# A change to a kernel

A Trainium2 kernel in Tile for eight cores. Each change is traced through the code before it is run; then its result is given, and at the end why.

## The inputs

From the reference program:

~~~python
kernel_name = 'mk_macaron_d1_jaxref_r8_a60bdd'
~~~

The reference program's inputs, by name, type and shape, before any split over the cores:

~~~text
L0_attn_x: bfloat16 [1, 2048, 128]
L0_attn_wq: bfloat16 [128, 128]
L0_attn_w_down: bfloat16 [128, 64]
L0_attn_wk_up: bfloat16 [64, 128]
L0_attn_wv_up: bfloat16 [64, 128]
L0_attn_wo: bfloat16 [128, 128]
L0_ffn_in_proj_w: bfloat16 [384, 128]
L0_ffn_in_proj_b: bfloat16 [384]
L0_ffn_out_proj_w: bfloat16 [128, 128]
L0_ffn_out_proj_b: bfloat16 [128]
L0_ffn_ln1_g: bfloat16 [128]
L0_ffn_ln1_b: bfloat16 [128]
L0_ffn_ln2_g: bfloat16 [128]
L0_ffn_ln2_b: bfloat16 [128]
L0_ffn_wg: bfloat16 [128, 8]
L0_ffn_w1: bfloat16 [8, 128, 512]
L0_ffn_b1: bfloat16 [8, 512]
L0_ffn_w2: bfloat16 [8, 512, 128]
L0_ffn_b2: bfloat16 [8, 128]
~~~

## The kernel

This version passes the check below.

~~~python
import numpy as np
import ml_dtypes
import concourse.bass as bass
from concourse import mybir
from contextlib import ExitStack
BF = mybir.dt.bfloat16
F32 = mybir.dt.float32
U32 = mybir.dt.uint32
ALU = mybir.AluOpType
AF = mybir.ActivationFunctionType
ALL = [list(range(8))]
CORES = ("core_a", "core_b", "hbm")
SCALE = float(1.0 / np.sqrt(np.float32(8.0)))
def input_shard_spec():
    return {
        "L0_ffn_w1": (CORES, None, None),
        "L0_ffn_w2": (CORES, None, None),
        "L0_ffn_b1": (CORES, None),
        "L0_ffn_b2": (CORES, None),
    }
def _shared_table():
    p = np.arange(128)
    ident = np.eye(128)
    center = np.eye(128) - 1.0 / 128
    both = []
    for j in (p % 4, p // 2 % 4):
        both.append(((j[:, None] == j[None]) & (p[:, None] < p[None])).astype(float))
        both.append((j[:, None] == np.arange(4)[None]).astype(float))
    perm = np.zeros((128, 128))
    perm[p, p // 8 * 8 + p % 4 * 2 + p // 4 % 2] = 1
    head = (p[:, None] // 8 % 8 == np.arange(8)[None]).astype(float)
    iota = np.tile(np.arange(8.0), (128, 1))
    return np.concatenate([ident, center, both[0], both[2], perm, both[1], both[3], head, iota], 1).astype(np.float32)
def _core_table():
    p = np.arange(128)
    inv = 1.0 / 10000.0 ** (np.arange(0, 8, 2, dtype=np.float32) / 8)
    freq = inv[(p % 8) // 2]
    out = np.zeros((8, 128, 896), np.float32)
    for c in range(8):
        for a in range(2):
            tok = ((4 * a + p % 4) * 256 + 32 * c + p // 4).astype(np.float32)
            ang = (tok[None] * freq[:, None]).astype(np.float32)
            out[c, :, a * 256 : a * 256 + 128] = np.cos(ang)
            out[c, :, a * 256 + 128 : a * 256 + 256] = np.sin(ang)
        out[c, 0, 512:640] = np.where(p // 16 > c, -30000.0, 0.0)
        out[c, 64, 512:640] = out[c, 0, 512:640]
        for f, jj in enumerate((p % 4, p // 2 % 4)):
            for r in range(8):
                for j in range(4):
                    out[c, r * 4 + j, 640 + 128 * f : 768 + 128 * f] = (j < jj) | ((j == jj) & (r < c))
    return out
def kernel(tc, ins, outs):
    nc = tc.nc
    I = {k.replace("L0_ffn_", "").replace("L0_attn_", "a_"): v for k, v in ins.items()}
    out = outs[0]
    bf = ml_dtypes.bfloat16
    shared_d = nc.inline_tensor(_shared_table().astype(bf), name="shared_tab")
    core_d = nc.inline_tensor(_core_table().astype(bf), name="core_tab")
    E = mybir.EngineType
    with ExitStack() as es:
        es.enter_context(tc.manual_schedule(engines={E.PE, E.Activation, E.DVE, E.Pool}))
        wp = es.enter_context(tc.sbuf_pool(name="wp", bufs=1))
        sp = es.enter_context(tc.sbuf_pool(name="sp", bufs=2))
        pp = es.enter_context(tc.sbuf_pool(name="pp", bufs=10))
        psS = es.enter_context(tc.psum_pool(name="psS", bufs=3))
        psA = es.enter_context(tc.psum_pool(name="psA", bufs=1))
        psM = es.enter_context(tc.psum_pool(name="psM", bufs=1))
        def W(shape, dt=BF, name=None):
            return wp.tile(shape, dt, name=name)
        def M(dt=F32, wide=True):
            n = 512 if dt == F32 else 1024
            if wide:
                return psS.tile([128, 2 * n], dt, name="S", tag="S")
            return psM.tile([128, n], dt, name="m", tag="m")
        sh = W([128, 664], BF, "sh")
        nc.scalar.dma_start(out=sh[:], in_=shared_d[:, :])
        ident, center, perm = sh[:, 0:128], sh[:, 128:256], sh[:, 512:640]
        before = sh[:, 256:384], sh[:, 384:512]
        page = sh[:, 640:644], sh[:, 644:648]
        head, iota = sh[:, 648:656], sh[:, 656:664]
        wv_s, ow_s = W([128, 128], BF, "wv_s"), W([128, 128], BF, "ow_s")
        nc.scalar.dma_start(out=ow_s[:], in_=I["out_proj_w"][:, :])
        nc.scalar.dma_start(out=wv_s[:], in_=I["in_proj_w"][256:384, :])
        w1_s, w2_s = W([128, 512], BF, "w1_s"), W([128, 4, 128], BF, "w2_s")
        nc.scalar.preload_act_table_set("natural_log_exp_and_others")
        pid = nc.sync.partition_id()
        xv = I["a_x"][0].rearrange("(a j r i) d -> r a i j d", a=2, r=8, i=32)
        x_in = []
        for a in range(2):
            t = W([128, 128], BF, f"x{a}")
            nc.sync.dma_start(out=t[:], in_=xv[bass.ds(pid, 1), a])
            x_in.append(t)
        nc.sync.dma_start(out=w1_s[:], in_=I["w1"][0])
        nc.sync.dma_start(out=w2_s[:], in_=I["w2"][0].rearrange("(f p) k -> p f k", p=128))
        ct = W([128, 896], BF, "ct")
        nc.sync.dma_start(out=ct[:], in_=core_d[bass.ds(pid, 1)].rearrange("o p f -> (o p) f"))
        maskK, prior = ct[:, 512:640], (ct[:, 640:768], ct[:, 768:896])
        rowsO, rowsG, rowsB = (W([128, 128], BF, "rows" + n) for n in "OGB")
        for t in (rowsO, rowsG, rowsB):
            nc.vector.memset(t[:], 0.0)
        nc.gpsimd.dma_start(out=rowsO[0:1, :], in_=I["in_proj_b"][256:384].unsqueeze(0))
        nc.gpsimd.dma_start(out=rowsO[1:2, :], in_=I["out_proj_b"][:].unsqueeze(0))
        nc.gpsimd.dma_start(out=rowsG[0:1, :], in_=I["ln1_g"][:].unsqueeze(0))
        nc.gpsimd.dma_start(out=rowsG[1:2, :], in_=I["ln1_b"][:].unsqueeze(0))
        nc.gpsimd.dma_start(out=rowsB[0:4, :], in_=I["b1"][0].rearrange("(f p) -> f p", p=128))
        nc.gpsimd.dma_start(out=rowsB[4:5, :], in_=I["b2"][:, :])
        nc.gpsimd.dma_start(out=rowsB[5:6, :], in_=I["ln2_g"][:].unsqueeze(0))
        nc.gpsimd.dma_start(out=rowsB[6:7, :], in_=I["ln2_b"][:].unsqueeze(0))
        eps = W([128, 1], F32, "eps")
        nc.vector.memset(eps[:], 1e-5)
        mhalf = W([128, 1], F32, "mhalf")
        nc.vector.memset(mhalf[:], -0.5)
        warm_s = W([128, 512], BF, "warm_s")
        nc.vector.memset(warm_s[:], 0.0)
        ones = W([128, 128], BF, "ones")
        nc.vector.memset(ones[:], 1.0)
        onesH = W([128, 4, 32], BF, "onesH")
        nc.vector.memset(onesH[:], 0.0)
        for hh in range(4):
            nc.vector.memset(onesH[:, hh, 8 * hh : 8 * hh + 8], 1.0)
        wg_s = W([128, 8], BF, "wg_s")
        nc.sync.dma_start(out=wg_s[:], in_=I["wg"][:, :])
        wq_s, wd_s = W([128, 128], BF, "wq_s"), W([128, 64], BF, "wd_s")
        wkv_s, wo_s = W([64, 2, 128], BF, "wkv_s"), W([128, 128], BF, "wo_s")
        nc.sync.dma_start(out=wd_s[:], in_=I["a_w_down"][:, :])
        nc.sync.dma_start(out=wkv_s[:, 0, :], in_=I["a_wk_up"][:, :])
        nc.sync.dma_start(out=wkv_s[:, 1, :], in_=I["a_wv_up"][:, :])
        nc.sync.dma_start(out=wq_s[:], in_=I["a_wq"][:, :])
        nc.sync.dma_start(out=wo_s[:], in_=I["a_wo"][:, :])
        W12all = W([128, 8, 128], BF, "W12all")
        b12all = W([128, 128], BF, "b12all")
        Call = [[W([128, 8], BF, f"C{f}{a}") for a in range(2)] for f in range(2)]
        Kall = [W([128, 8, 128], BF, f"K{a}") for a in range(2)]
        Vall = [W([128, 8, 128], BF, f"V{a}") for a in range(2)]
        Fall = [W([64, 8, 2, 128], BF, f"F{a}") for a in range(2)]
        nc.gpsimd.memset(b12all[:].bitcast(F32), 0.0)
        for f in range(2):
            for a in range(2):
                nc.vector.memset(Call[f][a][:], 0.0)
        ohT = [[W([128, 128], BF, f"ohT{f}{a}") for a in range(2)] for f in range(2)]
        for f in range(2):
            for a in range(2):
                nc.gpsimd.memset(ohT[f][a][:].bitcast(F32), 0.0)
        shared_outs = [W12all, b12all, *Call[0], *Call[1], *Kall, *Vall, *Fall]
        cc = es.enter_context(
            tc.collective(replica_groups=ALL, shared_outs=[t[:] for t in shared_outs], sems=12)
        )
        sem_of = {id(t): cc.sems[n] for n, t in enumerate(shared_outs)}
        def gather(dst, src, pattern, to=None, **kw):
            s = sem_of[id(dst)]
            inc = 0
            for t, f in zip(to or [dst[:]], src if isinstance(src, list) else [src]):
                inc += cc.remote_dma_broadcast_einops(t, f, remote_sem=s, repeat=pattern, **kw)
            cc.wait_inc(s, inc, acquire=[dst[:]])
        Qf = [W([128, 2, 4, 128], BF, f"Qf{a}") for a in range(2)]
        Vp = [W([128, 8, 4, 4, 32], BF, f"Vp{a}") for a in range(2)]
        for n in range(3):
            nc.vector.memset(Vp[0][:, 2 * n : 2 * n + 2], 0.0)
        nc.gpsimd.memset(Vp[1][:].rearrange("p x g h c -> p (x g h c)").bitcast(F32), 0.0)
        ident32 = W([128, 128], F32, "ident32")
        nc.vector.tensor_copy(ident32[:], ident)
        center32 = W([128, 128], F32, "center32")
        nc.vector.tensor_copy(center32[:], center)
        perm32 = W([128, 128], F32, "perm32")
        nc.gpsimd.tensor_copy(perm32[:], perm)
        head32 = W([128, 8], F32, "head32")
        nc.gpsimd.tensor_copy(head32[:], head)
        iota32 = W([128, 8], U32, "iota32")
        nc.vector.tensor_copy(iota32[:], iota)
        owT = W([128, 128], BF, "owT")
        M1 = W([128, 128], F32, "M1")
        cols = W([128, 2], F32, "cols")
        biasbc = W([128, 128], F32, "biasbc")
        g1c, b1c = cols[:, 0:1], cols[:, 1:2]
        def row(rows, n):
            return ident[:, n : n + 1].to_broadcast([128, 128]), rows[:]
        wg32 = W([128, 8], F32, "wg32")
        w12, b12 = W([128, 128], BF, "w12"), W([1, 128], BF, "b12")
        rep = W([128, 4, 128], F32, "rep")
        g1b, b1b, g2h, b2h = (rep[:, n, :] for n in range(4))
        wqk = W([128, 4, 128], BF, "wqk")
        wvv = W([128, 128], BF, "wvv")
        def fold():
            owT_p = M(BF)
            nc.tensor.transpose(owT_p[:, 0:128], ow_s[:], ident)
            nc.vector.tensor_copy(owT[:], owT_p[:, 0:128])
            wf_p = M()
            nc.tensor.matmul(wf_p[:, 0:128], wv_s[:], owT[:], start=True, stop=True)
            G = W([128, 128], F32, "G")
            nc.vector.tensor_tensor(G[:], wf_p[:, 0:128], ident32[:], op=ALU.add)
            nc.vector.memset(Vp[0][:, 6:8], 0.0)
            yield
            M1_p = M()
            nc.tensor.matmul(M1_p[:, 0:128], center32[:], G[:], start=True, stop=True)
            nc.vector.tensor_copy(M1[:], M1_p[:, 0:128])
            yield
            rowsO_p = M(BF)
            nc.tensor.transpose(rowsO_p[:, 0:128], rowsO[:], ident)
            bvb = W([128, 1], BF, "bvb")
            nc.scalar.copy(bvb[:], rowsO_p[:, 0:1])
            bias_p = M()
            nc.tensor.matmul(bias_p[:, 0:128], bvb[:].to_broadcast([128, 128]), owT[:], start=True, stop=False)
            nc.tensor.matmul(bias_p[:, 0:128], *row(rowsO, 1), start=False, stop=True)
            nc.scalar.copy(biasbc[:], bias_p[:, 0:128])
            yield
        def setup():
            w1T_p = M(BF)
            for f in range(4):
                nc.tensor.transpose(w1T_p[:, f * 128 : f * 128 + 128], w1_s[:, f * 128 : f * 128 + 128], ident)
            w1T = W([128, 512], BF, "w1T")
            nc.scalar.copy(w1T[:], w1T_p[:, 0:512])
            yield
            w12_p = M()
            for f in range(4):
                nc.tensor.matmul(w12_p[:, 0:128], w1T[:, f * 128 : f * 128 + 128], w2_s[:, f, :], start=f == 0, stop=f == 3)
            nc.scalar.copy(w12[:], w12_p[:, 0:128])
            gather(W12all, w12[:], "R p f -> S p R f")
            rowsG_p = M(BF)
            nc.tensor.transpose(rowsG_p[:, 0:128], rowsG[:], ident)
            nc.scalar.copy(cols[:], rowsG_p[:, 0:2])
            nc.scalar.copy(wg32[:], wg_s[:])
            yield
            colB_p = M(BF)
            nc.tensor.transpose(colB_p[:, 0:128], rowsB[:], ident)
            colsb = W([128, 4], BF, "colsb")
            nc.scalar.copy(colsb[:], colB_p[:, 0:4])
            rep_p = M()
            for n, src in enumerate((row(rowsG, 0), row(rowsG, 1), row(rowsB, 5), row(rowsB, 6))):
                nc.tensor.matmul(rep_p[:, n * 128 : n * 128 + 128], *src, start=True, stop=True)
            b12_p = M()
            for f in range(4):
                nc.tensor.matmul(b12_p[0:1, 0:128], colsb[:, f : f + 1], w2_s[:, f, :], start=f == 0, stop=False)
            nc.tensor.matmul(b12_p[0:1, 0:128], ident[:, 4:5], rowsB[:], start=False, stop=True)
            yield
            nc.scalar.copy(b12[:], b12_p[0:1, 0:128])
            gather(b12all, b12[:], "R p f -> S (R p) f", to=[b12all[0:8]])
            nc.scalar.copy(rep[:, 0:2, :].rearrange("p a b -> p (a b)"), rep_p[:, 0:256])
            nc.scalar.mul(rep[:, 2:4, :].rearrange("p a b -> p (a b)"), rep_p[:, 256:512], 0.5)
            yield
            wdT_p = M(BF)
            nc.tensor.transpose(wdT_p[0:64, 0:128], wd_s[:], ident)
            wdT = W([64, 128], BF, "wdT")
            nc.scalar.copy(wdT[:], wdT_p[0:64, 0:128])
            wkv_p = M()
            nc.tensor.matmul(wkv_p[:, 0:256], wdT[:], wkv_s[:].rearrange("p a b -> p (a b)"), start=True, stop=True)
            nc.scalar.copy(wvv[:], wkv_p[:, 128:256])
            nc.scalar.copy(wqk[:, 0, :], wkv_p[:, 0:128])
            nc.scalar.copy(wqk[:, 2, :], wq_s[:])
            yield
            for w in (0, 2):
                pair = lambda n: wqk[:, n, :].rearrange("p (m two) -> p m two", two=2)
                nc.scalar.mul(pair(w + 1)[:, :, 0], pair(w)[:, :, 1], -1.0)
                nc.scalar.copy(pair(w + 1)[:, :, 1], pair(w)[:, :, 0])
            yield
        def moments(src, nm):
            s6 = sp.tile([128, 6], F32, name="s6")
            nc.vector.bn_stats(s6[:], src)
            mv = sp.tile([128, 2], F32, name="mv" + nm)
            nc.vector.bn_aggr(mv[:], s6[:])
            return mv
        def rsqrt(mv, nm, pool):
            r = sp.tile([128, 1], F32, name="r" + nm)
            if pool:
                nc.gpsimd.tensor_tensor(r[:], mv[:, 1:2], eps[:], op=ALU.add)
                nc.gpsimd.tensor_tensor(r[:], r[:], mhalf[:], op=ALU.pow)
            else:
                nc.scalar.activation(r[:], mv[:, 1:2], AF.Ln, bias=eps[:])
                nc.scalar.activation(r[:], r[:], AF.Exp, scale=-0.5)
            return r[:]
        def ffn(f, a, xin, idn, dst, shadow, pool):
            def m(dt=F32):
                return M(dt, wide=not shadow)
            def rstd(mv, nm, bit):
                return rsqrt(mv, nm, pool & bit)
            def copy(o, i):
                if shadow and f:
                    nc.vector.tensor_copy(o, i)
                else:
                    nc.scalar.copy(o, i)
            xT_p = m(BF if idn is ident else F32)
            nc.tensor.transpose(xT_p[:, 0:128], xin, idn)
            xT = sp.tile([128, 128], F32, name="xT")
            copy(xT[:], xT_p[:, 0:128])
            mv0 = moments(xin, "0")
            yield
            r0 = rstd(mv0, "0", 1)
            yield
            z = m()
            nc.tensor.matmul(z[:, 0:128], xT[:], M1[:], start=True, stop=True)
            yield
            u = sp.tile([128, 128], F32, name="u")
            nc.vector.scalar_tensor_tensor(u[:], z[:, 0:128], r0, biasbc[:], op0=ALU.mult, op1=ALU.add)
            mv1 = moments(u[:], "1")
            m1 = mv1[:, 0:1]
            yield
            r1 = rstd(mv1, "1", 1)
            yield
            n1 = sp.tile([128, 128], F32, name="n1")
            nc.vector.tensor_scalar(n1[:], u[:], m1, r1, op0=ALU.subtract, op1=ALU.mult)
            yield
            nT_p = m()
            nc.tensor.transpose(nT_p[:, 0:128], n1[:], ident32[:])
            yield
            yT = sp.tile([128, 128], F32, name="yT")
            nc.vector.tensor_scalar(yT[:], nT_p[:, 0:128], g1c, b1c, op0=ALU.mult, op1=ALU.add)
            yield
            lg = m()
            nc.tensor.matmul(lg[:, 0:8], yT[:], wg32[:], start=True, stop=True)
            yTb = sp.tile([128, 128], BF, name="yTb")
            (nc.vector.tensor_copy if shadow else nc.scalar.copy)(yTb[:], yT[:])
            yield
            wideP = not shadow
            def experts(h, P):
                nc.tensor.matmul(P, yTb[:], W12all[:, 4 * h : 4 * h + 4, :].rearrange("p e k -> p (e k)"), start=True, stop=True)
            if wideP:
                P = [psS.tile([128, 8, 128], F32, name="S", tag="S") for h in range(2)]
                for h in range(2):
                    experts(h, P[h][:, 0:4, :].rearrange("p e k -> p (e k)"))
                yield
            mx = sp.tile([128, 8], F32, name="mx")
            nc.vector.max(mx[:], lg[:, 0:8])
            ix = sp.tile([128, 8], U32, name="ix")
            nc.vector.max_index(ix[:], mx[:], lg[:, 0:8])
            oh = sp.tile([128, 8], BF, name="oh")
            nc.vector.tensor_tensor(oh[:], iota32[:], ix[:, 0:1].to_broadcast([128, 8]), op=ALU.is_equal)
            nmx = sp.tile([128, 1], F32, name="nmx")
            nc.vector.tensor_scalar(nmx[:], mx[:, 0:1], -1.0, None, op0=ALU.mult)
            lgs = lg[:, 0:8]
            if shadow:
                lgs = sp.tile([128, 8], F32, name="lgs")
                nc.vector.tensor_copy(lgs[:], lg[:, 0:8])
                lgs = lgs[:]
            if not shadow:
                oh32 = sp.tile([128, 8], F32, name="oh32")
                nc.vector.tensor_tensor(oh32[:], iota32[:], ix[:, 0:1].to_broadcast([128, 8]), op=ALU.is_equal)
            yield
            ex = sp.tile([128, 8], F32, name="ex")
            es_ = sp.tile([128, 1], F32, name="es_")
            nc.scalar.activation(ex[:], lgs, AF.Exp, bias=nmx[:], accum_out=es_[:])
            cnt = M(wide=False)
            nc.tensor.matmul(cnt[0:4, 0:8], page[f], oh[:], start=True, stop=True)
            cs = sp.tile([4, 8], BF, name="cs")
            nc.vector.tensor_copy(cs[:], cnt[0:4, 0:8])
            gather(Call[f][a], cs[:], "R p f -> S (R p) f", to=[Call[f][a][0:32]])
            ohT_p = M(wide=False)
            nc.tensor.matmul(ohT_p[0:8, 0:128], oh[:], ident, start=True, stop=True)
            yield
            (nc.vector.tensor_copy if shadow else nc.scalar.copy)(ohT[f][a][0:8, :], ohT_p[0:8, 0:128])
            y1 = sp.tile([128, 128], F32, name="y1")
            nc.gpsimd.tensor_tensor(y1[:], n1[:], g1b, op=ALU.mult)
            nc.gpsimd.tensor_tensor(y1[:], y1[:], b1b, op=ALU.add)
            xb = sp.tile([128, 128], F32, name="xb")
            nc.gpsimd.tensor_tensor(xb[:], xin, b2h, op=ALU.add)
            gate = sp.tile([128, 1], F32, name="gate")
            nc.vector.reciprocal(gate[:], es_[:])
            yield
            pm = [sp.tile([128, 4, 128], BF, name=f"pm{h}") for h in range(2)]
            def chosen(h, P):
                nc.vector.tensor_tensor(
                    pm[h][:], P, oh[:, 4 * h : 4 * h + 4].unsqueeze(2).to_broadcast([128, 4, 128]), op=ALU.mult
                )
            if not shadow:
                for e in range(4):
                    nc.scalar.mul(pm[1][:, e, :], P[1][:, e, :], oh32[:, 4 + e : 5 + e])
                chosen(0, P[0][:, 0:4, :])
                yield
            else:
                for h in range(2):
                    P = m()
                    experts(h, P[:, 0:512])
                    yield
                    chosen(h, P[:, 0:512].rearrange("p (e k) -> p e k", e=4))
                    yield
            osel_p = m()
            for e in range(8):
                nc.tensor.matmul(osel_p[:, 0:128], ident, pm[e // 4][:, e % 4, :], start=e == 0, stop=False)
            nc.tensor.matmul(osel_p[:, 0:128], ohT[f][a][:], b12all[:], start=False, stop=True)
            yield
            if shadow:
                osel = sp.tile([128, 128], F32, name="osel")
                nc.vector.tensor_copy(osel[:], osel_p[:, 0:128])
                osel = osel[:]
            else:
                osel = osel_p[:, 0:128]
            yield
            loc = M(wide=False)
            nc.tensor.matmul(loc[:, 0:8], before[f], oh[:], start=True, stop=False)
            if a == 1:
                nc.tensor.matmul(loc[:, 0:8], ones[:], Call[f][0][:], start=False, stop=False)
            nc.tensor.matmul(loc[:, 0:8], prior[f], Call[f][a][:], start=False, stop=True)
            yield
            kj = sp.tile([128, 8], F32, name="kj")
            keep = sp.tile([128, 1], F32, name="keep")
            nc.vector.scalar_tensor_tensor(kj[:], loc[:, 0:8], 256.0, oh[:], op0=ALU.is_lt, op1=ALU.mult, accum_out=keep[:])
            gk = sp.tile([128, 1], F32, name="gk")
            nc.vector.tensor_tensor(gk[:], keep[:], gate[:], op=ALU.mult)
            u2 = sp.tile([128, 128], F32, name="u2")
            nc.vector.scalar_tensor_tensor(u2[:], osel, gk[:], y1[:], op0=ALU.mult, op1=ALU.add)
            mv2 = moments(u2[:], "2")
            m2 = mv2[:, 0:1]
            yield
            r2 = rstd(mv2, "2", 2)
            t = sp.tile([128, 128], F32, name="t")
            nc.vector.scalar_tensor_tensor(t[:], u2[:], m2, g2h, op0=ALU.subtract, op1=ALU.mult)
            yield
            nc.vector.scalar_tensor_tensor(dst, t[:], r2, xb[:], op0=ALU.mult, op1=ALU.add)
            yield
        x1 = [W([128, 128], F32, f"x1{a}") for a in range(2)]
        x2 = [W([128, 128], F32, f"x2{a}") for a in range(2)]
        y3 = [W([128, 128], BF, f"y3{a}") for a in range(2)]
        def qkv(a, shadow):
            def m(dt=F32):
                return M(dt, wide=not shadow)
            mv3 = moments(x1[a][:], "3")
            m3 = mv3[:, 0:1]
            yield
            r3 = rsqrt(mv3, "3", shadow)
            yield
            xn = sp.tile([128, 128], BF, name="xn")
            nc.vector.tensor_scalar(xn[:], x1[a][:], m3, r3, op0=ALU.subtract, op1=ALU.mult)
            yield
            xT_p = m(BF)
            nc.tensor.transpose(xT_p[:, 0:128], xn[:], ident)
            yield
            xnT = sp.tile([128, 128], BF, name="xnT")
            nc.vector.tensor_copy(xnT[:], xT_p[:, 0:128])
            yield
            k_p, q_p = m(), None if shadow else m()
            if shadow:
                q_p = k_p[:, 256:512]
            for w in range(4):
                dst = k_p[:, w * 128 : w * 128 + 128] if w < 2 else q_p[:, w * 128 - 256 : w * 128 - 128]
                nc.tensor.matmul(dst, wqk[:, w, :], xnT[:], start=True, stop=True)
            v_p = None
            if not shadow:
                v_p = m()
                nc.tensor.matmul(v_p[:, 0:128], xnT[:], wvv[:], start=True, stop=True)
            yield
            cs_ = ct[:, a * 256 : a * 256 + 256]
            abk = sp.tile([128, 256], F32, name="abk")
            nc.vector.tensor_tensor(abk[:], k_p[:, 0:256], cs_, op=ALU.mult)
            kx = sp.tile([128, 128], BF, name="kx")
            nc.vector.tensor_tensor(kx[:], abk[:, 0:128], abk[:, 128:256], op=ALU.add)
            gather(Kall[a], kx[:], "R p t -> S p R t")
            abq = sp.tile([128, 256], F32, name="abq")
            nc.vector.tensor_tensor(abq[:], q_p[:, 0:256], cs_, op=ALU.mult)
            qx = sp.tile([128, 4, 32], BF, name="qx")
            perm = lambda ap: ap.rearrange("p (i j) -> p j i", j=4)
            nc.vector.tensor_tensor(qx[:], perm(abq[:, 0:128]), perm(abq[:, 128:256]), op=ALU.add)
            yield
            if shadow:
                v_p = m()
                nc.tensor.matmul(v_p[:, 0:128], xnT[:], wvv[:], start=True, stop=True)
                yield
            v = sp.tile([128, 128], BF, name="v")
            if shadow:
                nc.vector.tensor_copy(v[:], v_p[:, 0:128])
            else:
                nc.scalar.copy(v[:], v_p[:, 0:128])
            gather(Vall[a], v[:], "R (i jh) f -> S (R i) jh f", sizes={"jh": 8, "i": 16})
            for gl in range(2):
                if gl and not shadow:
                    for hh in range(4):
                        nc.scalar.mul(Qf[a][:, 1, hh, :], qx[:].rearrange("p j i -> p (j i)"), head32[:, 4 + hh : 5 + hh])
                    continue
                nc.vector.tensor_tensor(
                    Qf[a][:, gl, :, :],
                    qx[:].rearrange("p j i -> p (j i)").unsqueeze(1).to_broadcast([128, 4, 128]),
                    head[:, 4 * gl : 4 * gl + 4].unsqueeze(2).to_broadcast([128, 4, 128]),
                    op=ALU.mult,
                )
            yield
            flat = Vp[a][:].rearrange("p x g h c -> p (x g) (h c)")
            vsrc = Vall[a][:].rearrange("p x (g c) -> p (x g) c", g=4)
            for hh in range(4):
                nc.vector.tensor_copy(flat[:, :, 40 * hh : 40 * hh + 8], vsrc[:, :, 8 * hh : 8 * hh + 8])
            yield
        def attend(a, fill):
            acc = psA.tile([128, 4, 128], F32, name="acc", tag="acc")
            blocks = [(b, j, h) for b in range(a + 1) for j in range(4) for h in range(2)]
            units = []
            two = []
            for blk in blocks:
                b, j, h = blk
                nj = 4 - j if b == a else 4
                if nj >= 3:
                    units.append(([(blk, 0), (blk, 2)], nj * 128, 1, []))
                    units.append(([(blk, 1), (blk, 3)], nj * 128, 1, [blk]))
                    if len(units) == 4:
                        units[1], units[2] = units[2], units[1]
                elif nj == 2:
                    units.append(([(blk, g) for g in (0, 1, 2, 3)], 256, 2, [blk]))
                else:
                    two.append(blk)
                    if len(two) == 2:
                        units.append(([(bk, g) for g in range(4) for bk in two], 128, 4, list(two)))
            where = {}
            started = []
            def qk(unit, boost):
                pieces, n, per, _ = unit
                S = psS.tile([128, 2, 512], F32, name="S", tag="S")
                if boost:
                    nc.tensor.matmul(S[:, 0, :], ones[:], warm_s[:], start=True, stop=True)
                half = len(pieces) // 2
                for step in range(2):
                    for q0 in range(half):
                        for q in (q0, q0 + half):
                            blk, g = pieces[q]
                            b, j, h = blk
                            diag = b == a
                            if step and not diag:
                                continue
                            rows = slice(0, 64) if g < 2 else slice(64, 128)
                            dst = S[:, q // per, (q % per) * n : (q % per) * n + n]
                            if step == 0:
                                nc.tensor.matmul(
                                    dst,
                                    Kall[b][rows].rearrange("p r (i x) -> p (r i) x", x=8)[:, :, 4 * h + j],
                                    Qf[a][rows, g % 2, :, 32 * (j if diag else 0) : 128],
                                    start=q % per == 0,
                                    stop=not diag,
                                    skip_group_check=True,
                                )
                            else:
                                nc.tensor.matmul(
                                    dst.rearrange("p (h c) -> p h c", h=4)[:, :, 0:32],
                                    maskK[rows],
                                    ones[rows].rearrange("p (h c) -> p h c", h=4),
                                    start=False,
                                    stop=True,
                                    skip_group_check=True,
                                )
                P = pp.tile([128, 2, 512], BF, name="P")
                nc.scalar.activation(P[:, :, 0 : per * n], S[:, :, 0 : per * n], AF.Exp, scale=SCALE)
                for q, (blk, g) in enumerate(pieces):
                    where[(blk, g)] = P[:, q // per, (q % per) * n : (q % per) * n + n]
            def pv(blk):
                b, j, h = blk
                j0 = j if b == a else 0
                for which in range(2):
                    for hh in range(4):
                        for g in range(4):
                            src = where[(blk, g)].rearrange("p (h c) -> p h c", h=4)[:, hh, :]
                            lhsT = Vp[b][:, 4 * h + j, g, hh, :] if which == 0 else onesH[:, hh, :]
                            nc.tensor.matmul(
                                acc[32 * g : 32 * g + 32, which, 32 * j0 : 128],
                                lhsT,
                                src,
                                start=not started and which == 0 and hh == 0,
                                stop=blk == blocks[-1] and which == 1 and hh == 3,
                                skip_group_check=True,
                            )
                started.append(blk)
            lag = 3
            for n in range(len(units) + lag):
                if n < len(units):
                    qk(units[n], a == 0)
                    fill()
                if n >= lag:
                    for blk in units[n - lag][3]:
                        pv(blk)
                fill()
            R = sp.tile([128, 128], F32, name="R")
            nc.vector.reciprocal(R[:], acc[:, 1, :])
            On = sp.tile([128, 128], BF, name="On")
            nc.vector.tensor_tensor(
                On[:].rearrange("p (i j two) -> p j i two", j=4, two=2),
                acc[:, 0, :].rearrange("p (j i two) -> p j i two", j=4, two=2),
                R[:].rearrange("p (j i two) -> p j i two", j=4, two=2),
                op=ALU.mult,
            )
            at_p = M(wide=False)
            nc.tensor.matmul(at_p[:, 0:128], perm32[:], x1[a][:], start=True, stop=False)
            nc.tensor.matmul(at_p[:, 0:128], On[:], wo_s[:], start=False, stop=True)
            nc.vector.tensor_copy(x2[a][:], at_p[:, 0:128])
        def finish(a):
            gather(Fall[a], y3[a][:], "R (ij two) f -> S ij R two f", sizes={"two": 2})
            ov = out[0].rearrange("(a j r i two) d -> a i j r (two d)", a=2, r=8, i=16, two=2)
            nc.sync.dma_start(out=ov[a], in_=Fall[a][:].rearrange("p r two d -> p r (two d)"))
        def run(gen):
            for _ in gen:
                pass
        def chain(*gens):
            for g in gens:
                yield from g
        def zipped(g0, g1, lead):
            n = 0
            for _ in g0:
                n += 1
                if n > lead:
                    next(g1, None)
        scratch = []
        def warm(n, cols=512):
            if not scratch:
                scratch.append(psA.tile([128, 4, 128], F32, name="acc", tag="acc"))
            for _ in range(n):
                nc.tensor.matmul(
                    scratch[0][:].rearrange("p a b -> p (a b)")[:, 0:cols], ones[:], warm_s[:, 0:cols], start=True, stop=True
                )
        first = chain(ffn(0, 0, x_in[0][:], ident, x1[0][:], False, 0), qkv(0, False))
        second = chain(ffn(0, 1, x_in[1][:], ident, x1[1][:], True, 2), qkv(1, True))
        prep = chain(fold(), setup())
        def go(order):
            for ch in order:
                if ch.isdigit():
                    warm(int(ch))
                else:
                    next({"a": first, "b": second, "s": prep}[ch], None)
        go("6s2a1s1a1sa1sba1asbaa1saasaaaaaba1abasbasb2a1a2a1a1a4aaa")
        assert next(prep, None) is None
        run(first)
        scratch.clear()
        attend(0, lambda: next(second, None))
        run(second)
        third = ffn(1, 0, x2[0][:], ident32[:], y3[0][:], True, 3)
        attend(1, lambda: next(third, None))
        run(third)
        finish(0)
        run(ffn(1, 1, x2[1][:], ident32[:], y3[1][:], False, 0))
        finish(1)
~~~

## The check

Each version is built for the chip and then run in the instruction-level simulator with its race detector on. The run must end, and the outputs must be finite and agree with the reference within bounds. A version can fail by a data race, a semaphore race, a deadlock, NaN or inf, wrong values, a read of memory that it has not written, or a refusal by the build. The simulator fills memory that was never written with NaN and refuses most reads of bytes that still belong to an earlier tile. Tile gives a tile its slot at its first write; tiles of one tag take their slots in the order in which the code first writes them, while other ready work may be reordered; a deadlock over slots is found when the kernel is built.

## Change 1, to the kernel above

~~~diff
--- before.py
+++ after.py
@@ -62,13 +62,16 @@
         wp = es.enter_context(tc.sbuf_pool(name="wp", bufs=1))
         sp = es.enter_context(tc.sbuf_pool(name="sp", bufs=2))
         pp = es.enter_context(tc.sbuf_pool(name="pp", bufs=10))
-        psS = es.enter_context(tc.psum_pool(name="psS", bufs=3))
-        psA = es.enter_context(tc.psum_pool(name="psA", bufs=1))
-        psM = es.enter_context(tc.psum_pool(name="psM", bufs=1))
+        early = es.enter_context(ExitStack())
+        psP = early.enter_context(tc.psum_pool(name="psP", bufs=7))
+        psW = early.enter_context(tc.psum_pool(name="psW", bufs=1))
+        psS = psA = psM = None
         def W(shape, dt=BF, name=None):
             return wp.tile(shape, dt, name=name)
         def M(dt=F32, wide=True):
             n = 512 if dt == F32 else 1024
+            if psS is None:
+                return psP.tile([128, n], dt, name="p", tag="p")
             if wide:
                 return psS.tile([128, 2 * n], dt, name="S", tag="S")
             return psM.tile([128, n], dt, name="m", tag="m")
@@ -313,9 +316,10 @@
             def experts(h, P):
                 nc.tensor.matmul(P, yTb[:], W12all[:, 4 * h : 4 * h + 4, :].rearrange("p e k -> p (e k)"), start=True, stop=True)
             if wideP:
-                P = [psS.tile([128, 8, 128], F32, name="S", tag="S") for h in range(2)]
+                P = [m()[:, 0:512] for h in range(2)]
                 for h in range(2):
-                    experts(h, P[h][:, 0:4, :].rearrange("p e k -> p (e k)"))
+                    experts(h, P[h])
+                P = [t.rearrange("p (e k) -> p e k", e=4) for t in P]
                 yield
             mx = sp.tile([128, 8], F32, name="mx")
             nc.vector.max(mx[:], lg[:, 0:8])
@@ -342,7 +346,7 @@
             cs = sp.tile([4, 8], BF, name="cs")
             nc.vector.tensor_copy(cs[:], cnt[0:4, 0:8])
             gather(Call[f][a], cs[:], "R p f -> S (R p) f", to=[Call[f][a][0:32]])
-            ohT_p = M(wide=False)
+            ohT_p = cnt[:, 128:256]
             nc.tensor.matmul(ohT_p[0:8, 0:128], oh[:], ident, start=True, stop=True)
             yield
             (nc.vector.tensor_copy if shadow else nc.scalar.copy)(ohT[f][a][0:8, :], ohT_p[0:8, 0:128])
@@ -475,11 +479,9 @@
             for hh in range(4):
                 nc.vector.tensor_copy(flat[:, :, 40 * hh : 40 * hh + 8], vsrc[:, :, 8 * hh : 8 * hh + 8])
             yield
-        def attend(a, fill):
-            acc = psA.tile([128, 4, 128], F32, name="acc", tag="acc")
+        def plan(a):
             blocks = [(b, j, h) for b in range(a + 1) for j in range(4) for h in range(2)]
-            units = []
-            two = []
+            units, two = [], []
             for blk in blocks:
                 b, j, h = blk
                 nj = 4 - j if b == a else 4
@@ -494,14 +496,19 @@
                     two.append(blk)
                     if len(two) == 2:
                         units.append(([(bk, g) for g in range(4) for bk in two], 128, 4, list(two)))
-            where = {}
-            started = []
-            def qk(unit, boost):
-                pieces, n, per, _ = unit
+            return blocks, units
+        def attend(tiles, fill, ended, boost):
+            work = []
+            for a in tiles:
+                blocks, units = plan(a)
+                work += [(a, n, blocks, u) for n, u in enumerate(units)]
+            where, accs = {}, {}
+            def qk(a, n, unit):
+                pieces, cols, per, _ = unit
                 S = psS.tile([128, 2, 512], F32, name="S", tag="S")
-                if boost:
+                half = len(pieces) // 2
+                if boost(a, n):
                     nc.tensor.matmul(S[:, 0, :], ones[:], warm_s[:], start=True, stop=True)
-                half = len(pieces) // 2
                 for step in range(2):
                     for q0 in range(half):
                         for q in (q0, q0 + half):
@@ -511,7 +518,7 @@
                             if step and not diag:
                                 continue
                             rows = slice(0, 64) if g < 2 else slice(64, 128)
-                            dst = S[:, q // per, (q % per) * n : (q % per) * n + n]
+                            dst = S[:, q // per, (q % per) * cols : (q % per) * cols + cols]
                             if step == 0:
                                 nc.tensor.matmul(
                                     dst,
@@ -531,48 +538,57 @@
                                     skip_group_check=True,
                                 )
                 P = pp.tile([128, 2, 512], BF, name="P")
-                nc.scalar.activation(P[:, :, 0 : per * n], S[:, :, 0 : per * n], AF.Exp, scale=SCALE)
+                nc.scalar.activation(P[:, :, 0 : per * cols], S[:, :, 0 : per * cols], AF.Exp, scale=SCALE)
                 for q, (blk, g) in enumerate(pieces):
-                    where[(blk, g)] = P[:, q // per, (q % per) * n : (q % per) * n + n]
-            def pv(blk):
+                    where[(a, blk, g)] = P[:, q // per, (q % per) * cols : (q % per) * cols + cols]
+            def pv(a, blk, blocks):
                 b, j, h = blk
+                first = a not in accs
+                if first:
+                    accs[a] = psA.tile([128, 4, 128], F32, name="acc", tag="acc")
                 j0 = j if b == a else 0
                 for which in range(2):
                     for hh in range(4):
                         for g in range(4):
-                            src = where[(blk, g)].rearrange("p (h c) -> p h c", h=4)[:, hh, :]
+                            src = where[(a, blk, g)].rearrange("p (h c) -> p h c", h=4)[:, hh, :]
                             lhsT = Vp[b][:, 4 * h + j, g, hh, :] if which == 0 else onesH[:, hh, :]
                             nc.tensor.matmul(
-                                acc[32 * g : 32 * g + 32, which, 32 * j0 : 128],
+                                accs[a][32 * g : 32 * g + 32, which, 32 * j0 : 128],
                                 lhsT,
                                 src,
-                                start=not started and which == 0 and hh == 0,
+                                start=first and which == 0 and hh == 0,
                                 stop=blk == blocks[-1] and which == 1 and hh == 3,
                                 skip_group_check=True,
                             )
-                started.append(blk)
+                if blk == blocks[-1]:
+                    ended(a, accs[a])
             lag = 3
-            for n in range(len(units) + lag):
-                if n < len(units):
-                    qk(units[n], a == 0)
-                    fill()
-                if n >= lag:
-                    for blk in units[n - lag][3]:
-                        pv(blk)
-                fill()
+            for m in range(len(work) + lag):
+                if m < len(work):
+                    a, n, blocks, unit = work[m]
+                    qk(a, n, unit)
+                if m >= lag:
+                    a, n, blocks, unit = work[m - lag]
+                    for blk in unit[3]:
+                        pv(a, blk, blocks)
+                fill(m)
+        def normalized(a, acc):
+            On = sp.tile([128, 128], BF, name="On")
             R = sp.tile([128, 128], F32, name="R")
             nc.vector.reciprocal(R[:], acc[:, 1, :])
-            On = sp.tile([128, 128], BF, name="On")
             nc.vector.tensor_tensor(
                 On[:].rearrange("p (i j two) -> p j i two", j=4, two=2),
                 acc[:, 0, :].rearrange("p (j i two) -> p j i two", j=4, two=2),
                 R[:].rearrange("p (j i two) -> p j i two", j=4, two=2),
                 op=ALU.mult,
             )
+            return On
+        def residual(a, On):
             at_p = M(wide=False)
             nc.tensor.matmul(at_p[:, 0:128], perm32[:], x1[a][:], start=True, stop=False)
             nc.tensor.matmul(at_p[:, 0:128], On[:], wo_s[:], start=False, stop=True)
             nc.vector.tensor_copy(x2[a][:], at_p[:, 0:128])
+            yield
         def finish(a):
             gather(Fall[a], y3[a][:], "R (ij two) f -> S ij R two f", sizes={"two": 2})
             ov = out[0].rearrange("(a j r i two) d -> a i j r (two d)", a=2, r=8, i=16, two=2)
@@ -592,13 +608,13 @@
         scratch = []
         def warm(n, cols=512):
             if not scratch:
-                scratch.append(psA.tile([128, 4, 128], F32, name="acc", tag="acc"))
+                scratch.append((psA or psW).tile([128, 4, 128], F32, name="acc", tag="acc"))
             for _ in range(n):
                 nc.tensor.matmul(
                     scratch[0][:].rearrange("p a b -> p (a b)")[:, 0:cols], ones[:], warm_s[:, 0:cols], start=True, stop=True
                 )
         first = chain(ffn(0, 0, x_in[0][:], ident, x1[0][:], False, 0), qkv(0, False))
-        second = chain(ffn(0, 1, x_in[1][:], ident, x1[1][:], True, 2), qkv(1, True))
+        second = chain(ffn(0, 1, x_in[1][:], ident, x1[1][:], False, 0), qkv(1, False))
         prep = chain(fold(), setup())
         def go(order):
             for ch in order:
@@ -606,15 +622,24 @@
                     warm(int(ch))
                 else:
                     next({"a": first, "b": second, "s": prep}[ch], None)
-        go("6s2a1s1a1sa1sba1asbaa1saasaaaaaba1abasbasb2a1a2a1a1a4aaa")
+        go("6s2a1s1a1sab1sbabasbabssabababababababsababbabsababababababababababab")
         assert next(prep, None) is None
         run(first)
+        run(second)
         scratch.clear()
-        attend(0, lambda: next(second, None))
-        run(second)
-        third = ffn(1, 0, x2[0][:], ident32[:], y3[0][:], True, 3)
-        attend(1, lambda: next(third, None))
-        run(third)
+        early.close()
+        psS, psA, psM = (
+            es.enter_context(tc.psum_pool(name=n, bufs=b, reuse_waits="tile")) for n, b in (("psS", 3), ("psA", 1), ("psM", 1))
+        )
+        On = {}
+        third = []
+        def ended(a, acc):
+            On[a] = normalized(a, acc)
+            if a == 0:
+                third.append(chain(residual(0, On[0]), ffn(1, 0, x2[0][:], ident32[:], y3[0][:], True, 3)))
+        attend((0, 1), lambda m: third and next(third[0], None), ended, lambda a, n: a == 0)
+        run(residual(1, On[1]))
+        run(third[0])
         finish(0)
         run(ffn(1, 1, x2[1][:], ident32[:], y3[1][:], False, 0))
         finish(1)
~~~

### Trace

1. Hunks in order.
- Pools: `psP` (7 slots) and `psW` (1) sit in a nested stack `early`. `psS`, `psA` and `psM` start as `None`, and `M` returns a one-bank `p` tile while `psS is None`.
- `experts`: `P` becomes two `m()[:, 0:512]` views.
- `ohT_p` becomes `cnt[:, 128:256]`.
- `attend` is split into `plan`, one merged unit list, `accs` per tile, `ended`, `normalized` and `residual`.
- `warm` uses `psA or psW`.
- `second` becomes non-shadow, and `go` has a new order.
- `early.close()`, then three pools with `reuse_waits="tile"`; `third` starts inside `attend`.

2. Space. A `p` tile is 512 fp32 or 1024 bf16, which is 2 KiB or one bank. 7 + 1 = 8 banks. Later 3×2 + 1 + 1 = 8. The widest early uses are `rep_p` at 512 columns and `experts` at 512, each within one bank. Closed by the arithmetic.

3. Does the new `go` order read anything before it is made? Numbering the yields, prep has 3 + 6 = 9, and the string holds nine `s`. Order: s1 a1 s2 a2 s3 a3 b1 s4 b2 a4 b3 a5 s5 b4 a6 b5 s6 s7, seven `ab` pairs (a7 b6 to a13 b12), s8, a14 b13 a15 b14 b15 a16 b16, s9, then the remaining pairs.
- `M1` is written at s2 and read at a3. `biasbc` is written at s3 and read at a4.
- `cols` and `wg32` come at s5, read from a8 on. `W12all` is gathered at s5 and read at a10.
- `b12all` and `rep` come at s7, read at a13 and a15.
- `wqk` and `wvv` come at s8/s9; qkv starts at a21.

Every writer precedes its reader. The assert on `next(prep, None)` holds.

4. Can seven `p` slots deadlock with two interleaved wide generators? The four engines keep written order, so what counts is how many tiles still have a later reader at each first write.
- Up to s7, transients and at most `rep_p` plus `b12_p` are live.
- a9 `lg`: by b8, `nT_p` of both is read. a10 adds two P, making 3. b9 `lg`, making 4. b10 adds two P, making 6.
- a12: `nc.scalar.activation(ex[:], lgs, ...)` is the last read of the first `lg` and is written before `cnt`. 5 + 1 = 6.
- a13 reads `ohT_p`, making 5. b12 drops the second `lg` and adds its `cnt`, making 5.
- s8 adds `wdT_p` and `wkv_p`, at most 7. Its readers are in s8 itself.
- a14 frees two P, b13 a `cnt`, b14 two P. After that at most two `osel_p` and two `loc` are live, then qkv's three per generator, 6 at most.

Seven suffice when a released slot is taken from a free pool. Under strict rotation, `wkv_p` would want the slot of the first generator's `P[1]`, whose reader `nc.scalar.mul(pm[1]...)` follows the copy of `wkv_p` on ScalarE, and that would be a cycle. The scheduler allocates from a free pool, so the count closes this, with a thin margin.

5. SBUF `sp` tags with two slots: each name occurs once per generator except the transient `s6`, and two generators run. At most two live tiles per tag, in the same order. `cs`, `kx` and `v` are held by their gathers, one per generator. Closed; `third` starts only after `run(second)`.

6. Does `ohT_p` inside the `cnt` bank lose counts or collide? `nc.vector.tensor_copy(cs[:], cnt[0:4, 0:8])` is written before the second matmul. The Trainium skill's PSUM page says `first_mm` clears bits, not data, over the bank, and that two engines on one bank × quadrant collide. Dependency tracking serializes same-bank accesses of two engines within one tensor, so the copy ends before the write. Columns 128:256 are written before the copy to `ohT` reads rows 0:8. Closed by that ordering.

7. Merged attention. For tile 0, `plan` gives 4 + 4 + 2 + 1 = 11 units. Tile 1 gives 16 + 11 = 27. Total 38, so m runs 0 to 40.
- m=0: qk of unit 0 only. The first trip with pv is m=3, whose unit has an empty list. After the swap, unit 2 carries the first block, so m=5 starts `accs[0]` with `first` true for all four g, clearing each quadrant's bits once. `which == 1` columns then overwrite, as the bits are clear.
- m=13: unit 10 ends block (0,3,1); `ended` issues `normalized(0)` before any pv of tile 1. `accs[1]` is first written later, so the single `psA` slot is freed by reads already issued.
- m=40 ends tile 1.
- P tiles: lag 3 plus paired halves stays near six, below 10.

8. Is `where` still unambiguous? Tile 1 reuses block keys of tile 0, but the key is now `(a, blk, g)`. `dst` uses `cols`, the unit's own width. `half` is set before use. Closed.

9. Does `run(residual(1, On[1]))` block on the one `psM` slot? If `third` were paused with a live `m` tile, `at_p` would wait on a reader behind its own copy on VectorE. `fill` advances `third` from m=13 through m=40, 28 times. `third` has 1 + 22 yields: nine through `lg`, three through `gate`, four for experts, then `osel_p`, its copy, `loc`, `u2`, `t`, `dst`. It finishes by m=36. Closed by count.

10. Within `third`, does one `m` slot suffice? `lg` is copied to `lgs` before `cnt`. `cnt` is read before the first experts tile, each P is consumed before the next, and `osel` is copied before `loc`. `at_p` is copied to `x2[0]` before `xT_p`. Closed.

11. Final `ffn(1, 1, ...)`: `lg` and two P hold three `S` slots; `osel_p` follows `chosen`. `cnt` is read before `loc` takes `m`. Enough.

12. Pool handover: banks of `psP` and `psW` are reused by `psS`, `psA` and `psM`. All early readers are issued by `run(second)`, and `warm` is not called later. The new pools ask for `reuse_waits="tile"`, whose name requests waits on the earlier tiles; its body is left out. `M` sees the rebinding because `psS` is a closure variable. `third` takes its tiles after the switch, and the second exit of `early` at the end is empty.

13. Legality: `second` moves copies and `nc.scalar.mul` to ScalarE, with PSUM or SBUF inputs and SBUF outputs; the skill's PSUM page allows the PSUM reads. `head32` and `oh32` are [P, 1] fp32 scales. GpSimd still sees only SBUF operands.

14. Weighing: no certain fault was met. The riskiest new access is `wkv_p` at s8 among seven `p` slots, closed by at most seven live tiles under free-pool allocation. Next is the bank handover, which rests on `reuse_waits`. The forecast is a pass, with residual risk of a build deadlock.

Verdict before the run: it passes the check (chance of passing: 80 in 100).

### Result

The version passed the check.

## Why change 1 passed

A near version deadlocked:

~~~text
concourse.bass_interp.DeadlockException: Deadlock detected!
Tile S_378 (needed by I-380, InstMatmult from kernel.py::314) is waiting for a slot of tag 'S' (without tag= or offset=, a tile's tag is its name) of pool 'psS' (bufs=3); all of that tag's slots are held by S_360, S_361, S_364.
If the tiles on a line above must be live at the same time, raise bufs= for their tag or give some of them another tag.
Core 0, ins I-381, InstMatmult from kernel.py::314 deadlocked waiting for instruction I-380, InstMatmult from kernel.py::314 to start in instruction I-381
[cut]
~~~

From that version to this one (the hunks that bear on the fault; 2 others are left out):

~~~diff
--- before.py
+++ after.py
@@ -63,11 +63,14 @@
         sp = es.enter_context(tc.sbuf_pool(name="sp", bufs=2))
         pp = es.enter_context(tc.sbuf_pool(name="pp", bufs=10))
-        psS = es.enter_context(tc.psum_pool(name="psS", bufs=3))
-        psA = es.enter_context(tc.psum_pool(name="psA", bufs=1))
-        psM = es.enter_context(tc.psum_pool(name="psM", bufs=1))
+        early = es.enter_context(ExitStack())
+        psP = early.enter_context(tc.psum_pool(name="psP", bufs=7))
+        psW = early.enter_context(tc.psum_pool(name="psW", bufs=1))
+        psS = psA = psM = None
         def W(shape, dt=BF, name=None):
             return wp.tile(shape, dt, name=name)
         def M(dt=F32, wide=True):
             n = 512 if dt == F32 else 1024
+            if psS is None:
+                return psP.tile([128, n], dt, name="p", tag="p")
             if wide:
                 return psS.tile([128, 2 * n], dt, name="S", tag="S")
@@ -314,7 +317,8 @@
                 nc.tensor.matmul(P, yTb[:], W12all[:, 4 * h : 4 * h + 4, :].rearrange("p e k -> p (e k)"), start=True, stop=True)
             if wideP:
-                P = [psS.tile([128, 8, 128], F32, name="S", tag="S") for h in range(2)]
+                P = [m()[:, 0:512] for h in range(2)]
                 for h in range(2):
-                    experts(h, P[h][:, 0:4, :].rearrange("p e k -> p (e k)"))
+                    experts(h, P[h])
+                P = [t.rearrange("p (e k) -> p e k", e=4) for t in P]
                 yield
             mx = sp.tile([128, 8], F32, name="mx")
@@ -619,9 +623,13 @@
                 else:
                     next({"a": first, "b": second, "s": prep}[ch], None)
-        go("6s2a1s1a1sab1sbabasbabsababababababsababsbabsababababababababababab")
+        go("6s2a1s1a1sab1sbabasbabssabababababababsababbabsababababababababababab")
         assert next(prep, None) is None
         run(first)
         run(second)
         scratch.clear()
+        early.close()
+        psS, psA, psM = (
+            es.enter_context(tc.psum_pool(name=n, bufs=b, reuse_waits="tile")) for n, b in (("psS", 3), ("psA", 1), ("psM", 1))
+        )
         On = {}
         third = []
~~~

The likeliest break was slot exhaustion once both early streams ran wide. The near version had three two-bank `S` slots. Its message says S_378, at the `experts` line, waited while S_360, S_361 and S_364 held all three.

The message does not say what these tiles are. If tiles and instructions share one counter, the ids fit exactly: 360/361 are the first stream's two `P`, 364 the second stream's `lg`, 378 the second's first `P`. If so, none can be freed. TensorE's later `cnt` stands behind I-380, `cs` on VectorE needs `cnt`, and the `max` on the second `lg` and `chosen` come after `cs`. On ScalarE `nc.scalar.mul(pm[1]...)`, which reads the first stream's other `P`, follows the copy of `ohT_p`, which TensorE also writes after I-380.

Now `psP` with `bufs=7` gives one-bank tiles, so `P = [m()[:, 0:512] for h in range(2)]` takes two banks instead of four. At `s8` the count is at most seven: four `P`, `cnt`, `wdT_p` and `wkv_p`. It is six if `wdT_p` is released at its copy, which `wkv_p` needs before its first write. The second `s` moved before the `ab` run also lets `rep_p` and `b12_p` be read before the `P` tiles. In the near version's written order their reads come after the `P` tiles, but the message does not list them as holders, so this move is not the fault that it reports.

The deciding rule is in the message: tiles live together need that many slots of their tag. The original kernel avoided this by keeping the second stream in `psM`.

The trace in hindsight. The forecast was right. Step 4 decided it: its bound of at most seven at `s8` holds on recount, as do step 7's 38 units and step 9's 23 yields within 28 fills. Step 4 assumed free-pool allocation; its strict-rotation cycle is correctly counted (`wkv_p` comes seven tiles after the first `P[1]`), and the pass shows that the build does not end in that cycle. Step 12 rested on the name `reuse_waits="tile"`, whose body is left out; the pass settles the handover for the simulator only, not the chip.

To carry over. When two streams that ran in separate pools are interleaved in one tag, count the tiles whose last reader is still behind each first write in every engine's order, including tiles a third stream leaves unread.
